# Two gated cross-attention layers, each followed by a routed mixture-of-experts feed-forward

A Trainium2 kernel in raw Bass, and a series of changes to it. Each change is traced through the code, then its result is given.

The kernel keeps the token rows in `x_sb`, in tiles of 128 rows, and passes them through cross-attention, a routed expert stage with a shared expert, a second, quantised cross-attention, and a second expert stage. Each engine has its own program: the tensor engine multiplies and transposes into the eight banks of `PS`, the scalar engine evaluates activations and makes rounded copies, the Vector engine does the arithmetic and normalisation, and the other queues move and split weights. The helpers `steps`, `blocks` and `tiles` peel some steps in Python, run a hardware `Fori` loop with a register `base`, and finish with a trailing Python loop. Order between engines comes only from counting semaphores, awaited by plain `wait_ge` calls or by `at_least` as `base + n`, and from `meet` between phases. Inside one engine `drain()` separates a write from a dependent read.

## The inputs

The reference program's inputs, by name, type and shape:

~~~text
x: float32 [8, 256, 256]
ctx_2048: float32 [8, 64, 256]
g_xattn: float32 [2]
g_ffn: float32 [2]
L0_xattn_Wq: float32 [256, 256]
L0_xattn_Wg: float32 [256, 256]
L0_xattn_bg: float32 [256]
L0_xattn_Wkv: float32 [512, 256]
L0_xattn_Wo: float32 [256, 256]
L0_ffn_router_w: float32 [8, 256]
L0_ffn_w_gate: float32 [8, 256, 176]
L0_ffn_w_up: float32 [8, 256, 176]
L0_ffn_w_down: float32 [8, 176, 256]
L0_ffn_sw_gate: float32 [256, 704]
L0_ffn_sw_up: float32 [256, 704]
L0_ffn_sw_down: float32 [704, 256]
L0_ffn_shared_gate_w: float32 [256]
L1_xattn_Wq: float32 [256, 256]
L1_xattn_bq: float32 [256]
L1_xattn_Wkv: float32 [256, 512]
L1_xattn_bkv: float32 [512]
L1_xattn_Wp: float32 [256, 256]
L1_xattn_bp: float32 [256]
L1_ffn_router_w: float32 [16, 256]
L1_ffn_gate_w: float32 [16, 176, 256]
L1_ffn_up_w: float32 [16, 176, 256]
L1_ffn_down_w: float32 [16, 256, 176]
L1_ffn_shared_gate_w: float32 [704, 256]
L1_ffn_shared_up_w: float32 [704, 256]
L1_ffn_shared_down_w: float32 [256, 704]
L1_ffn_se_gate_w: float32 [1, 256]
~~~

## The kernel

This version passes the check below. Parts that the changes do not touch are left out, as marked.

~~~python
from contextlib import ExitStack
import concourse.bass as bass
from concourse import mybir
F32 = mybir.dt.float32
F16 = mybir.dt.float16
I32 = mybir.dt.int32
U32 = mybir.dt.uint32
ACT = mybir.ActivationFunctionType
ALU = mybir.AluOpType
AX = mybir.AxisListType.X
P = 128
D = 256
C = D // P
HEADS, HD = 16, 16
MAGIC = 1.5 * 2.0 ** 23
SW = 256.0
LN255 = 5.541263545158426
LN_EPS = 1e-5
Z_EPS = 1e-6
HL = ((0, 0), (0, 1), (1, 0))
class Count:
    def __init__(self, sem, start):
        self.sem, self.start = sem, start
def gated_flamingo(nc, a, out, stage=99):
    T = a["x"].shape[0]
    NT = T // P
    CTX = a["ctxT"].shape[1]
    NB = 8
    TB = T // NB
    SB_ = CTX // NB
    KT = CTX // P
    EI = a["dn0"].shape[1]
    EG = 2 * EI
    EC = EI // 2
    SI = a["sdn0"].shape[0]
    SG = 2 * SI
    SCH = SG // P
    SFULL = SI // P
    SREM = SI - SFULL * P
    E = (a["gu0"].shape[0], a["gu1"].shape[0])
    TOPK = (2, 4)
    NS = tuple((T * TOPK[l] + E[l] * (P - 1)) // P for l in range(2))
    xs = [nc.dram_tensor(f"expert_in_{l}", [NS[l] * P, D], F32, kind="Internal").ap() for l in range(2)]
    ys = [nc.dram_tensor(f"expert_out_{l}", [NS[l] * P, D], F32, kind="Internal").ap() for l in range(2)]
    with ExitStack() as ctx:
        def sb(name, shape, dt=F32):
            return ctx.enter_context(nc.sbuf_tensor("sb_" + name, shape, dt))
        def sem(name):
            return ctx.enter_context(nc.semaphore(name))
        PS = ctx.enter_context(nc.psum_tensor("PS", [P, 8, 512], F32))
# ... lines 51 to 65 left out
        EXP_COLS = 16 * (2 * C * EG + 2 * 2 * D)
# ... lines 67 to 69 left out
        GU = (region[:, half:half + 8 * 4 * EG // 1].rearrange("p (e h c n) -> p e h c n", e=8, h=2, c=C),
              region[:, 0:16 * 4 * EG].rearrange("p (e h c n) -> p e h c n", e=16, h=2, c=C))
        DN = (region[0:EC, half + 8 * 4 * EG:EXP_COLS].rearrange("p (e h c n) -> p e h c n", e=8, h=2, c=2),
# ... lines 73 to 77 left out
        KV = xnT[:, :, :, :].rearrange("p h c t -> p h (c t)").rearrange(
# ... lines 79 to 129 left out
        block = ctx.enter_context(nc.Block())
        def steps(eng, total, unroll, lead, tail, fn):
            rounds = (total - lead - tail) // unroll
            for s in range(lead):
                fn(0, s)
            with eng.Fori(0, rounds) as i:
                for s in range(unroll):
                    fn(i * unroll, lead + s)
            for s in range(lead + rounds * unroll, total):
                fn(0, s)
        def at_least(eng, s, base, n):
            if isinstance(base, int) and base + n <= 0:
                return
            if isinstance(s, Count):
                s, n = s.sem, n + s.start
            if isinstance(base, int):
                if base + n > 0:
                    eng.wait_ge(s, base + n)
            else:
                eng.wait_ge(s, base + n)
        def meet(eng, n):
            eng.drain().then_inc(phase, 1)
            eng.wait_ge(phase, 3 * n)
        w0f, w1f, ctxf = reg32[:, 0:2560], reg32[:, 2560:4608], reg32[:, 4608:5632]
        rwf = [reg32[:, 5632:5632 + C * 9], reg32[:, 5664:5664 + C * 17]]
        def inside(base, s, lo, hi):
            return not isinstance(base, int) or lo <= base + s < hi
        def bc(ap, n):
            return ap.unsqueeze(len(ap.shape)).broadcast_to(list(ap.shape) + [n])
# ... lines 159 to 168 left out
        def stats(t):
            xt = x_sb[:, t, :] if isinstance(t, int) else x_sb[:, t, :].rearrange("p o d -> p (o d)")
            m = mv[:, t, :] if isinstance(t, int) else mv[:, t, :].rearrange("p o d -> p (o d)")
            nc.vector.bn_stats(bst[:, :], xt)
            nc.vector.drain()
            nc.vector.bn_aggr(mv1[:, :], bst[:, :])
            nc.vector.drain()
            nc.vector.tensor_copy(m, mv1[:, :])
        def stats_end(n):
            nc.vector.drain()
            nc.vector.tensor_scalar(ve[:, :], mv[:, :, 1], LN_EPS, None, ALU.add).then_inc(stats_ready, 1)
        def mm3(out_, lhs, rhs, more=False, begun=False):
            for c in range(C):
                for n, (i, j) in enumerate(HL):
                    last = nc.tensor.matmul(out_, lhs(i, c), rhs(j, c), start=(c == 0 and n == 0 and not begun),
                                            stop=(c == C - 1 and n == 2 and not more))
            return last
        KSH = SFULL + 1
        BLK = T // 512
        def both(name, *first):
            s = sem(name)
            return Count(s, 0), Count(s, first[0])
# ... lines 191 to 224 left out
        def route_pe(pe, l):
            n = E[l] + 1
            for t in range(NT + 1):
# ... lines 228 to 234 left out
                if t >= 1:
# ... lines 236 to 239 left out
                    mm3(PS[:, 2 + (t - 1) % 2, 0:n], lambda i, c: xnT[:, i, c, (t - 1) * P:t * P],
                        lambda j, c: rw[l][:, j, c, :]).then_inc(r_lg[l].sem, 1)
            at_least(pe, r_sel[l], 0, 1)
            cnt = PS[:, 0, 0:(NT + 1) * E[l]]
# ... lines 244 to 250 left out
        def route_act(act, l):
            for t in range(NT):
                at_least(act, r_xT[l], 0, t + 1)
                nc.scalar.activation(xnT[:, 0, :, t * P:(t + 1) * P],
                                     PS[:, t % 2, 0:D].rearrange("p (c n) -> p c n", c=C), ACT.Copy).then_inc(r_xh[l].sem, 1)
            at_least(act, r_shift[l], 0, 1)
            nc.scalar.activation(ex[:, :, 0:E[l]], ex[:, :, 0:E[l]], ACT.Exp)
            nc.scalar.activation(sm[:, 1, :], lg[:, :, E[l]], ACT.Exp, scale=-1.0).then_inc(r_exp[l].sem, 1)
            meet(act, 3 + 5 * l)
        def route_dve(dve, l):
            n, k_ = E[l], TOPK[l]
            dve.wait_ge(rstd_ready, 2 + 2 * l)
            for t in range(NT + 2):
                if t < NT:
                    nc.vector.tensor_scalar(xnf[:, t, :], x_sb[:, t, :], mv[:, t, 0:1], rstd[:, t:t + 1],
                                            ALU.subtract, ALU.mult).then_inc(r_xn[l].sem, 1)
                if 1 <= t <= NT:
                    at_least(dve, r_xh[l], 0, t)
                    s = slice((t - 1) * P, t * P)
                    nc.vector.tensor_tensor(xnT[:, 1, :, s], PS[:, (t - 1) % 2, 0:D].rearrange("p (c n) -> p c n", c=C),
                                            xnT[:, 0, :, s], ALU.subtract).then_inc(r_xl[l].sem, 1)
                if t >= 2:
                    at_least(dve, r_lg[l], 0, t - 1)
# ... lines 274 to 276 left out
            L = lg[:, :, 0:n]
            nc.vector.tensor_reduce(sm[:, 0, :], L, AX, ALU.max)
            dve.drain()
            nc.vector.tensor_tensor(ex[:, :, 0:n], L, bc(sm[:, 0, :], n), ALU.subtract).then_inc(r_shift[l].sem, 1)
            for t in range(0, NT, 4):
                gt = wk1[:, 0:2].rearrange("p a b -> p (a b)")[:, 0:4 * n * n].rearrange("p (t e f) -> p t e f", t=4, e=n)
# ... lines 283 to 295 left out
            R = rank[:, :, 0:n]
            nc.vector.tensor_scalar(selm[:, 0:NT, 0:n], R, float(k_), None, ALU.is_lt).then_inc(r_sel[l].sem, 1)
            at_least(dve, r_exp[l], 0, 1)
            hot = wk1[:, 0:2].rearrange("p a b -> p (a b)")[:, 0:NT * n].rearrange("p (t e) -> p t e", e=n)
# ... lines 300 to 348 left out
        def tile_rows(ap, base, s):
            v = ap.rearrange("(t p) d -> t p d", p=P)
            return v[base + s] if isinstance(base, int) else \
                v[bass.ds(base + s, 1), :, :].rearrange("o p d -> (o p) d")
        def ffn_dma(sp, l):
            at_least(sp, scattered[l], 0, 16 * NT * TOPK[l])
            def slot_tile(base, s):
                u = s % 2
                if inside(base, s, 0, NS[l]):
# ... lines 358 to 363 left out
        def ffn_pool(pl, l):
            at_least(pl, r_slots[l], 0, 1)
            pl.wait_ge(zeroed[l], 16)
            for t in range(NT):
                for k in range(TOPK[l]):
                    nc.gpsimd.indirect_dma_start(xs[l][:, :], bass.IndirectOffsetOnAxis(ap=slotu[:, k, t:t + 1], axis=0),
                                                 xnf[:, t, :], None).then_inc(scattered[l].sem, 16)
            for u in range(2):
                at_least(pl, e_st[l][u], 0, 16 * ((NS[l] + 1 - u) // 2))
# ... lines 373 to 379 left out
        def ffn_pe(pe, l):
            pe.wait_ge(shared_ready[l], 1)
            def shared_step(base, s):
                u, k, b = s % 2, s % KSH, s // KSH
                q6 = base * KSH
                if inside(base, b, 0, BLK):
                    at_least(pe, s_h[l], q6, s - 1)
                    lo_ = (base + b) * 512 if isinstance(base, int) else None
                    rhs = (lambda j, c: xnT[:, j, c, lo_:lo_ + 512]) if lo_ is not None else \
                        (lambda j, c: xnT[:, j, c, bass.ds(base * 512 + b * 512, 512)])
                    for h in range(2 if k < SFULL else 1):
                        last = mm3(PS[:, 2 * u + h, :], lambda i, c: sgu[:, i, c, (2 * k + h) * P:(2 * k + h + 1) * P], rhs)
                    last.then_inc(s_gu[l].sem, 1)
                if inside(base, s, 1, 10 ** 6):
                    kd, v = (s - 1) % KSH, (s - 1) % 2
                    r = P if kd < SFULL else SREM
                    at_least(pe, s_hh[l], q6, s)
                    at_least(pe, s_hl[l], q6, s)
                    if kd == 0:
                        at_least(pe, s_accr[l], base, (s - 1) // KSH)
                    for i in range(4):
                        for n, (h, j) in enumerate(HL):
                            last = nc.tensor.matmul(PS[:, 4 + i, 0:D], wkh[0:r, 2 * h + v, i * P:(i + 1) * P],
                                                    sdn[0:r, j, kd, :], start=(kd == 0 and n == 0),
                                                    stop=(kd == KSH - 1 and n == 2))
                    last.then_inc(s_d[l].sem, 1)
# ... lines 406 to 410 left out
            def transposes(base, s):
                at_least(pe, e_ld[l][s % 2], base * 8, 16 * (s // 2 + 1))
                at_least(pe, e_xl[l], base, s - 1)
                for c in range(C):
                    last = nc.tensor.transpose(PS[:, s % 2, c * P:(c + 1) * P], xg[:, s % 2, c * P:(c + 1) * P], idf[:, :])
                last.then_inc(e_xT[l].sem, 1)
            def expert(base, s):
                j = slice(base + s, base + s + 1) if isinstance(base, int) else bass.ds(base + s, 1)
                return pe.value_load(texp[0:1, j], min_val=0, max_val=E[l] - 1)
            def slot_tile(base, s):
                u = s % 2
                if inside(base, s, 0, NS[l]):
# ... lines 423 to 426 left out
                    mm3(PS[:, 2 + u, 0:EG], lambda i, c: wkh[:, u, i * D + c * P:i * D + (c + 1) * P],
                        lambda h, c: GU[l][:, bass.ds(e, 1), h, c, :].rearrange("p o n -> p (o n)")).then_inc(e_gu[l].sem, 1)
                    if inside(base, s, 0, NS[l] - 1):
                        transposes(base, s + 1)
                if inside(base, s, 1, NS[l] + 1):
# ... lines 432 to 436 left out
                    mm3(PS[:, 6 + v, 0:D], lambda i, c: wkh[0:EC, 2 + v, i * D + c * P:i * D + (c + 1) * P],
                        lambda h, c: DN[l][:, bass.ds(e, 1), h, c, :].rearrange("p o n -> p (o n)")).then_inc(e_d[l].sem, 1)
                if inside(base, s, 0, NS[l]):
                    at_least(pe, e_h[l], base, s + 1)
                    at_least(pe, e_hl[l], base, s - 1)
                    for c in range(C):
                        last = nc.tensor.transpose(PS[0:EC, 4 + u, c * P:(c + 1) * P],
                                                   wk1[:, 2 + u, c * EC:(c + 1) * EC], idf[:, :])
                    last.then_inc(e_hT[l].sem, 1)
            transposes(0, 0)
            steps(pe, NS[l] + 1, 2, 2, 2, slot_tile)
            pe.drain().then_inc(experts_used, 1)
            meet(pe, 5 + 5 * l)
        def blocks(eng, fn):
            fn(0, 0)
            with eng.Fori(0, BLK - 1) as i:
                for s in range(1, KSH + 1):
                    fn(i, s)
            for s in range(1, KSH + 1):
                if s < KSH:
                    fn(BLK - 1, s)
            fn_last(fn)
        def fn_last(fn):
            fn(BLK - 1, KSH)
        def ffn_act(act, l):
            def shared_step(base, s):
                u, k, b = s % 2, s % KSH, s // KSH
                q6 = base * KSH
                if inside(base, b, 0, BLK):
                    r = P if k < SFULL else SREM
                    at_least(act, s_gu[l], q6, s + 1)
                    at_least(act, s_h[l], q6, s - 1)
                    nc.scalar.activation(wk1[0:r, u, :], PS[0:r, 2 * u, :], ACT.Silu, scale=1 / SW).then_inc(s_silu[l].sem, 1)
                    at_least(act, s_h[l], q6, s + 1)
                    at_least(act, s_d[l], q6, s - 1)
                    nc.scalar.activation(wkh[0:r, u, :], wk1[0:r, 2 + u, :], ACT.Copy).then_inc(s_hh[l].sem, 1)
            blocks(act, shared_step)
            meet(act, 4 + 5 * l)
            def high_x(base, s):
                at_least(act, e_xT[l], base, s + 1)
                at_least(act, e_gu[l], base, s - 1)
                nc.scalar.activation(wkh[:, s % 2, 0:D], PS[:, s % 2, 0:D], ACT.Copy).then_inc(e_xh[l].sem, 1)
            def slot_tile(base, s):
                u = s % 2
                at_least(act, e_gu[l], base, s + 1)
                at_least(act, e_h[l], base, s - 1)
                nc.scalar.activation(wk1[:, u, 0:EI], PS[:, 2 + u, 0:EI], ACT.Silu, scale=1 / SW).then_inc(e_silu[l].sem, 1)
                if inside(base, s, 0, NS[l] - 1):
                    high_x(base, s + 1)
                at_least(act, e_hT[l], base, s + 1)
                at_least(act, e_d[l], base, s - 1)
                nc.scalar.activation(wkh[0:EC, 2 + u, 0:D], PS[0:EC, 4 + u, 0:D], ACT.Copy).then_inc(e_hh[l].sem, 1)
            high_x(0, 0)
            steps(act, NS[l], 2, 2, 1, slot_tile)
            meet(act, 5 + 5 * l)
        def ffn_dve(dve, l):
            def shared_out(base, b):
                at_least(dve, s_d[l], base * KSH, (b + 1) * KSH)
                for i in range(4):
                    if isinstance(base, int):
                        t = 4 * (base + b) + i
                        xt, g = x_sb[:, t, :], sgate[:, t:t + 1]
                    else:
                        t = bass.ds(base * 4 + (4 * b + i), 1)
                        xt, g = x_sb[:, t, :].rearrange("p o d -> p (o d)"), sgate[:, t]
                    last = nc.vector.scalar_tensor_tensor(xt, PS[:, 4 + i, 0:D], g, xt, ALU.mult, ALU.add)
                last.then_inc(s_accr[l].sem, 1)
            def shared_step(base, s):
                u, k, b = s % 2, s % KSH, s // KSH
                q6 = base * KSH
                if k == 1 and inside(base, b, 1, 10 ** 6) and s > KSH:
                    shared_out(base, b - 1)
                if inside(base, b, 0, BLK):
                    r = P if k < SFULL else SREM
                    at_least(dve, s_silu[l], q6, s + 1)
                    at_least(dve, s_hh[l], q6, s - 1)
                    up = PS[0:r, 2 * u + 1, :] if k < SFULL else PS[SREM:2 * SREM, 2 * u, :]
                    nc.vector.scalar_tensor_tensor(wk1[0:r, 2 + u, :], up, 1 / SW, wk1[0:r, u, :],
                                                   ALU.mult, ALU.mult).then_inc(s_h[l].sem, 1)
                    at_least(dve, s_hh[l], q6, s + 1)
                    at_least(dve, s_d[l], q6, s - 1)
                    nc.vector.tensor_tensor(wkh[0:r, 2 + u, :], wk1[0:r, 2 + u, :], wkh[0:r, u, :],
                                            ALU.subtract).then_inc(s_hl[l].sem, 1)
            shared_step(0, 0)
            shared_step(0, 1)
            with dve.Fori(0, BLK - 1) as i:
                for s in range(2, KSH + 2):
                    shared_step(i, s)
            for s in range(2, KSH):
                shared_step(BLK - 1, s)
            shared_out(BLK - 1, 0)
            meet(dve, 4 + 5 * l)
            def low_x(base, s):
                at_least(dve, e_xh[l], base, s + 1)
                at_least(dve, e_gu[l], base, s - 1)
                nc.vector.tensor_tensor(wkh[:, s % 2, D:2 * D], PS[:, s % 2, 0:D], wkh[:, s % 2, 0:D],
                                        ALU.subtract).then_inc(e_xl[l].sem, 1)
            def slot_tile(base, s):
                u = s % 2
                if inside(base, s, 0, NS[l]):
# ... lines 537 to 544 left out
                    at_least(dve, e_d[l], base, s)
                    at_least(dve, e_st[l][v], base * 8, 16 * ((s - 1) // 2))
                    nc.vector.tensor_copy(xg[:, 2 + v, :], PS[:, 6 + v, 0:D]).then_inc(e_y[l].sem, 1)
                if inside(base, s, 0, NS[l]):
                    at_least(dve, e_hh[l], base, s + 1)
                    at_least(dve, e_d[l], base, s - 1)
                    nc.vector.tensor_tensor(wkh[0:EC, 2 + u, D:2 * D], PS[0:EC, 4 + u, 0:D], wkh[0:EC, 2 + u, 0:D],
                                            ALU.subtract).then_inc(e_hl[l].sem, 1)
            low_x(0, 0)
            steps(dve, NS[l] + 1, 2, 2, 2, slot_tile)
            for n in range(NT * TOPK[l]):
                t, k, r = n // TOPK[l], n % TOPK[l], n % 6
                at_least(dve, c_ld[l][r], 0, 16 * (n // 6 + 1))
                dve.drain()
                nc.vector.scalar_tensor_tensor(x_sb[:, t, :], xg[:, 4 + r, :], wsel[:, k, t:t + 1], x_sb[:, t, :],
                                               ALU.mult, ALU.add).then_inc(c_used[l].sem, 1)
                if k == TOPK[l] - 1 and l == 0:
                    dve.drain()
                    stats(t)
# ... lines 564 to 573 left out
        PAIRS = HEADS // 2
        NQ = NT * PAIRS
# ... lines 576 to 592 left out
        def attn1_keys_pe(pe):
# ... lines 594 to 597 left out
            for t in range(KT):
                mm3(PS[:, t, 0:D], lambda i, c: ctxT[:, i, c, t * P:(t + 1) * P],
                    lambda j, c: wa1[:, j, c, D:2 * D]).then_inc(p_k, 1)
            pe.wait_ge(p_vq, 1)
            for m in range(C):
# ... lines 603 to 614 left out
        def attn1_keys_act(act):
            act.wait_ge(p_vT, 1)
            for m in range(C):
                last = nc.scalar.activation(Vi[:, :, m * P:(m + 1) * P],
                                            PS[:, 6 + m, :].bitcast(F16)[:, 0:CTX].rearrange("p (t n) -> p t n", n=P),
                                            ACT.Copy)
            last.then_inc(p_vd, 1)
            act.wait_ge(p_zero, 1)
            for t in range(KT):
                act.wait_ge(p_kT, t + 1)
                for f in range(4):
                    r = slice(32 * f, 32 * (f + 1))
                    last = nc.scalar.activation(Kg[r, :, f, t * P:(t + 1) * P],
                                                PS[r, 4 + t % 2, :].bitcast(F16)[:, 0:4 * P].rearrange("p (g n) -> p g n", n=P),
                                                ACT.Copy)
                last.then_inc(p_kd, 1)
# ... lines 631 to 643 left out
        def attn1_keys_dve(dve):
# ... lines 645 to 660 left out
            for t in range(KT):
# ... lines 662 to 674 left out
                dve.drain()
                nc.vector.tensor_tensor(kk[:, :, 1, :], k3, kk[:, :, 0, :], ALU.subtract).then_inc(p_kq, 1)
        def row_of(base, s, ap):
            if isinstance(base, int):
                return ap[:, base + s]
            v = ap[:, bass.ds(base + s, 1)]
            return v if len(ap.shape) == 2 else v.rearrange("p o d -> p (o d)")
        def attn1_pe(pe):
            attn1_keys_pe(pe)
            meet(pe, 6)
            def queries(tb, ts):
                at_least(pe, q_xn, tb, ts + 1)
                at_least(pe, q_xl, tb, ts)
                for c in range(C):
                    last = nc.tensor.transpose(PS[:, 6, c * P:(c + 1) * P], q_row[:, c * P:(c + 1) * P], idf[:, :])
                last.then_inc(q_xT, 1)
                at_least(pe, q_xl, tb, ts + 1)
                at_least(pe, q_xh, tb, ts + 1)
                mm3(PS[:, 7, 0:D], lambda i, c: q_hl[:, i, c * P:(c + 1) * P],
                    lambda j, c: wa1[:, j, c, 0:D]).then_inc(q_ps, 1)
            def query_transposes(tb, ts):
                at_least(pe, q_int, tb, ts + 1)
                for g in range(4):
                    last = nc.tensor.transpose(PS[:, 7, :].bitcast(F16)[:, g * P:(g + 1) * P],
                                               q_i[:, g * P:(g + 1) * P], idh[:, :])
                last.then_inc(q_T, 1)
            def logits(base, s):
                tb, ts, pair, u = base, s // PAIRS, s % PAIRS, s % 2
                b8 = base * PAIRS
                if pair == 0:
                    at_least(pe, q_ready, tb, ts + 1)
                at_least(pe, h_exp, b8, s - 1)
                at_least(pe, h_max, b8, s - 1)
                for h in range(2):
                    head = 2 * pair + h
                    last = nc.tensor.matmul(PS[:, 2 * u + h, :], q_iT[ts % 2][:, head // 4, :], Kpad[:, head, :],
                                            start=True, stop=True)
                last.then_inc(h_qk, 1)
            def values(base, s):
                b8, u = base * PAIRS, s % 2
                at_least(pe, h_int, b8, s + 1)
                at_least(pe, h_pc, b8, s - 1)
                bank = PS[:, 4 + u, :].bitcast(F16)
                for h in range(2):
                    for k in range(KT):
                        last = nc.tensor.transpose(bank[:, (h * KT + k) * P:(h * KT + k + 1) * P],
                                                   h_p[u][:, h, k * P:(k + 1) * P], idh[:, :])
                last.then_inc(h_pT, 1)
            def weighted(base, s):
                b8, u, pair = base * PAIRS, s % 2, s % PAIRS
                at_least(pe, h_pc, b8, s + 1)
                if pair == 0:
                    at_least(pe, o_norm, base, s // PAIRS)
                pt = h_T[u].rearrange("p a b -> p (a b)")
                for h in range(2):
                    head = 2 * pair + h
                    for k in range(KT):
                        last = nc.tensor.matmul(PS[:, 6, D + head * HD:D + (head + 1) * HD],
                                                pt[:, (h * KT + k) * P:(h * KT + k + 1) * P],
                                                Vi[:, k, head * HD:(head + 1) * HD], start=(k == 0), stop=(k == KT - 1))
                last.then_inc(h_pv, 1)
            def output_transposes(tb, ts):
                at_least(pe, o_norm, tb, ts + 1)
                for c in range(C):
                    last = nc.tensor.transpose(PS[:, 7, c * P:(c + 1) * P], o_n[:, c * P:(c + 1) * P], idf[:, :])
                last.then_inc(o_T, 1)
            def project(tb, ts):
                at_least(pe, o_hi, tb, ts + 1)
                at_least(pe, o_lo, tb, ts + 1)
                at_least(pe, o_x, tb, ts)
                mm3(PS[:, 7, D:2 * D], lambda i, c: o_hl[:, i, c * P:(c + 1) * P],
                    lambda j, c: wa1[:, j, c, 3 * D:4 * D]).then_inc(o_y, 1)
            def step(base, s):
                ts, pair = s // PAIRS, s % PAIRS
                if inside(base * PAIRS, s, 0, NQ):
                    logits(base, s)
                if inside(base * PAIRS, s, 1, NQ + 1):
                    values(base, s - 1)
                if inside(base * PAIRS, s, 2, NQ + 2):
                    weighted(base, s - 2)
                if inside(base, ts, 1, NT + 1):
                    if pair == 2:
                        output_transposes(base, ts - 1)
                    if pair == 3:
                        project(base, ts - 1)
                if inside(base, ts, 0, NT - 1):
                    if pair == 4:
                        queries(base, ts + 1)
                    if pair == 6:
                        query_transposes(base, ts + 1)
            queries(0, 0)
            query_transposes(0, 0)
            tiles(pe, step)
            meet(pe, 7)
        def tiles(eng, step):
            for s in range(PAIRS):
                step(0, s)
            n = (NT - 3) // 2
            with eng.Fori(0, n) as i:
                for s in range(PAIRS, 3 * PAIRS):
                    step(i * 2, s)
            for s in range(PAIRS, (NT - 2 * n) * PAIRS + 4):
                step(2 * n, s)
        def attn1_act(act):
            attn1_keys_act(act)
            meet(act, 6)
            def queries(tb, ts):
                at_least(act, q_xT, tb, ts + 1)
                at_least(act, q_ps, tb, ts)
                nc.scalar.activation(q_hl[:, 0, :], PS[:, 6, 0:D], ACT.Copy).then_inc(q_xh, 1)
            def query_copies(tb, ts):
                at_least(act, q_T, tb, ts + 1)
                nc.scalar.activation(q_iT[ts % 2].rearrange("p g n -> p (g n)"), PS[:, 7, :].bitcast(F16)[:, 0:2 * D],
                                     ACT.Copy).then_inc(q_ready, 1)
            def exponentials(base, s):
                b8, u, pair = base * PAIRS, s % 2, s % PAIRS
                v = (s // PAIRS) % 2
                at_least(act, h_max, b8, s + 1)
                at_least(act, h_int, b8, s - 1)
                for h in range(2):
                    head = 2 * pair + h
                    last = nc.scalar.activation(h_e[u][:, h, :], PS[:, 2 * u + h, :], ACT.Exp, bias=h_nb[u][:, h:h + 1],
                                                scale=q_s[v][:, head:head + 1], accum_out=o_sum[v][:, head:head + 1])
                last.then_inc(h_exp, 1)
            def copies(base, s):
                b8, u = base * PAIRS, s % 2
                at_least(act, h_pT, b8, s + 1)
                at_least(act, h_pv, b8, s - 1)
                nc.scalar.activation(h_T[u].rearrange("p a b -> p (a b)"), PS[:, 4 + u, :].bitcast(F16),
                                     ACT.Copy).then_inc(h_pc, 1)
            def output_high(tb, ts):
                at_least(act, o_T, tb, ts + 1)
                at_least(act, o_y, tb, ts)
                for c in range(C):
                    last = nc.scalar.activation(o_hl[:, 0, c * P:(c + 1) * P], PS[:, 7, c * P:(c + 1) * P], ACT.Copy,
                                                scale=sv[:, c:c + 1])
                last.then_inc(o_hi, 1)
            def step(base, s):
                ts, pair = s // PAIRS, s % PAIRS
                if inside(base * PAIRS, s, 0, NQ):
                    exponentials(base, s)
                if inside(base * PAIRS, s, 1, NQ + 1):
                    copies(base, s - 1)
                if inside(base, ts, 1, NT + 1) and pair == 2:
                    output_high(base, ts - 1)
                if inside(base, ts, 0, NT - 1):
                    if pair == 4:
                        queries(base, ts + 1)
                    if pair == 6:
                        query_copies(base, ts + 1)
            queries(0, 0)
            query_copies(0, 0)
            tiles(act, step)
            meet(act, 7)
        def attn1_dve(dve):
            attn1_keys_dve(dve)
            meet(dve, 6)
            dve.wait_ge(rstd_ready, 3)
            def queries(tb, ts):
                at_least(dve, q_xT, tb, ts)
                nc.vector.tensor_scalar(q_row, row_of(tb, ts, x_sb), row_of(tb, ts, mv)[:, 0:1],
                                        row_of(tb, ts, rstd)[:, 0:1] if not isinstance(tb, int) else rstd[:, tb + ts:tb + ts + 1],
                                        ALU.subtract, ALU.mult).then_inc(q_xn, 1)
            def queries_low(tb, ts):
                at_least(dve, q_xh, tb, ts + 1)
                at_least(dve, q_ps, tb, ts)
                nc.vector.tensor_tensor(q_hl[:, 1, :], PS[:, 6, 0:D], q_hl[:, 0, :], ALU.subtract).then_inc(q_xl, 1)
            def query_integers(tb, ts):
                v = ts % 2
                at_least(dve, q_ps, tb, ts + 1)
                nc.vector.scalar_tensor_tensor(q_f, PS[:, 7, 0:D], 1 / SW, bq[:, :], ALU.mult, ALU.add)
                dve.drain()
                at_least(dve, h_exp, tb * PAIRS, (ts - 1) * PAIRS)
                quantise(dve, q_f, q_t, q_s[v], small[:, 0], HEADS, 0.25)
                nc.vector.tensor_scalar(q_ns[v], q_s[v], -1.0, None, ALU.mult)
                at_least(dve, q_T, tb, ts)
                nc.vector.tensor_scalar(q_i.rearrange("p (h i d) -> p h i d", i=2, d=HD),
                                        q_t.rearrange("p (h d) -> p h d", d=HD).unsqueeze(2).broadcast_to([P, HEADS, 2, HD]),
                                        MAGIC, -MAGIC, ALU.add, ALU.add).then_inc(q_int, 1)
            def maxima(base, s):
                b8, u, pair = base * PAIRS, s % 2, s % PAIRS
                v = (s // PAIRS) % 2
                at_least(dve, h_qk, b8, s + 1)
                at_least(dve, h_exp, b8, s - 1)
                nc.vector.tensor_reduce(h_mx[u], PS[:, 2 * u:2 * u + 2, :], AX, ALU.max)
                dve.drain()
                nc.vector.tensor_tensor(h_nb[u], h_mx[u], q_ns[v][:, 2 * pair:2 * pair + 2], ALU.mult)
                dve.drain()
                nc.vector.tensor_scalar(h_nb[u], h_nb[u], LN255, None, ALU.add).then_inc(h_max, 1)
            def integers(base, s):
                b8, u = base * PAIRS, s % 2
                at_least(dve, h_exp, b8, s + 1)
                at_least(dve, h_pT, b8, s - 1)
                nc.vector.tensor_scalar(h_p[u], h_e[u], MAGIC, -MAGIC, ALU.add, ALU.add).then_inc(h_int, 1)
            def normalised(tb, ts):
                v = ts % 2
                at_least(dve, h_pv, tb * PAIRS, (ts + 1) * PAIRS)
                at_least(dve, o_T, tb, ts)
                nc.vector.reciprocal(small[:, 1], o_sum[v])
                dve.drain()
                nc.vector.tensor_tensor(o_n.rearrange("p (h d) -> p h d", d=HD),
                                        PS[:, 6, D:2 * D].rearrange("p (h d) -> p h d", d=HD), bc(small[:, 1], HD),
                                        ALU.mult).then_inc(o_norm, 1)
            def output_low(tb, ts):
                at_least(dve, o_hi, tb, ts + 1)
                at_least(dve, o_y, tb, ts)
                for c in range(C):
                    last = nc.vector.scalar_tensor_tensor(o_hl[:, 1, c * P:(c + 1) * P], PS[:, 7, c * P:(c + 1) * P],
                                                          sv[:, c:c + 1], o_hl[:, 0, c * P:(c + 1) * P],
                                                          ALU.mult, ALU.subtract)
                last.then_inc(o_lo, 1)
            def update(tb, ts):
                at_least(dve, o_y, tb, ts + 1)
                xt = row_of(tb, ts, x_sb)
                nc.vector.scalar_tensor_tensor(xt, PS[:, 7, D:2 * D], tgw[:, 1:2], xt, ALU.mult, ALU.add)
                dve.drain()
                nc.vector.tensor_tensor(xt, xt, bp[:, :], ALU.add).then_inc(o_x, 1)
                dve.drain()
                nc.vector.bn_stats(bst[:, :], xt)
                dve.drain()
                nc.vector.bn_aggr(mv1[:, :], bst[:, :])
                dve.drain()
                nc.vector.tensor_copy(row_of(tb, ts, mv), mv1[:, :])
            def step(base, s):
                ts, pair = s // PAIRS, s % PAIRS
                if inside(base * PAIRS, s, 0, NQ):
                    maxima(base, s)
                if inside(base * PAIRS, s, 1, NQ + 1):
                    integers(base, s - 1)
                if inside(base, ts, 1, NT + 1):
                    if pair == 2:
                        normalised(base, ts - 1)
                    if pair == 3:
                        output_low(base, ts - 1)
                        update(base, ts - 1)
                if inside(base, ts, 0, NT - 1):
                    if pair == 3:
                        queries(base, ts + 1)
                    if pair == 4:
                        queries_low(base, ts + 1)
                    if pair == 5:
                        query_integers(base, ts + 1)
            queries(0, 0)
            queries_low(0, 0)
            query_integers(0, 0)
            tiles(dve, step)
            stats_end(3)
            meet(dve, 7)
        @block.sync
        def _(sp):
# ... lines 925 to 945 left out
            def load(slot, rounds, src, cols, rows=P):
                at_least(sp, stg_split[slot], *rounds)
                sp.dma_start(stg[0:rows, slot, 0:cols].rearrange("p (c n) -> p c n", n=src.shape[-1]), src)\
                    .then_inc(stg_loaded[slot], 16)
# ... lines 950 to 958 left out
                def two_experts(base, s):
                    for k in range(2):
                        e = base * 2 + 2 * s + k if isinstance(base, int) else bass.ds(base * 2 + (2 * s + k), 1)
                        ge = a[f"gu{l}"][e] if isinstance(base, int) else a[f"gu{l}"][e, :, :].rearrange("o h n -> (o h) n")
                        de = a[f"dn{l}"][e] if isinstance(base, int) else a[f"dn{l}"][e, :, :].rearrange("o h n -> (o h) n")
                        load(2 * k, (base, r0 + 2 + s), ge.rearrange("(c p) n -> p c n", c=C), 2 * EG)
                        load(2 * k + 1, (base, r0 + 2 + s), de.rearrange("(c p) n -> p c n", c=2), 2 * D, EC)
# ... lines 966 to 980 left out
        def split_on_pool(pl, slot, seen, cols, hi, lo, rows=P):
            pl.wait_ge(stg_loaded[slot], seen)
            w = stg[0:rows, slot, 0:cols]
            s = swb[0:rows, 0:1].broadcast_to([rows, cols])
            nc.gpsimd.tensor_tensor(hi, w, s, ALU.mult)
            nc.gpsimd.tensor_tensor(w, w, s, ALU.mult)
            pl.drain()
            return nc.gpsimd.tensor_tensor(lo, w, hi, ALU.subtract).then_inc(stg_split[slot], 1)
        def split_layer(pl, l, r0):
            if l == 1:
# ... lines 991 to 1050 left out
        def _(act):
            act.wait_ge(ld_ctx, 16)
            nc.scalar.activation(ctxT[:, 0].rearrange("p c n -> p (c n)"), ctxf, ACT.Copy).then_inc(hi_done, 1)
            act.wait_ge(ld_w0, 16)
            nc.scalar.activation(wa0[:, 0].rearrange("p c n -> p (c n)"), w0f, ACT.Copy, scale=SW).then_inc(hi_done, 1)
            act.wait_ge(ld_w1, 16)
            nc.scalar.activation(wa1[:, 0].rearrange("p c n -> p (c n)"), w1f, ACT.Copy, scale=SW).then_inc(hi_done, 1)
            act.wait_ge(ld_rw, 32)
            for l in range(2):
                nc.scalar.activation(rw[l][:, 0].rearrange("p c n -> p (c n)"), rwf[l], ACT.Copy, scale=SW).then_inc(hi_done, 1)
            act.wait_ge(ld_small, 112)
            nc.scalar.activation(tg[:, :], g4[:, :], ACT.Tanh).then_inc(tg_ready, 1)
            for t in range(KT):
# ... lines 1064 to 1068 left out
                nc.scalar.activation(wk1[:, 2 * u, D:2 * D], PS[:, u, 0:D], ACT.Relu, scale=1 / SW)
                nc.scalar.activation(wkh[:, 2 * u, 0:D], PS[:, u, D:2 * D], ACT.Copy, scale=1 / SW).then_inc(kv_parts, 1)
                act.wait_ge(kv_k, t + 1)
                nc.scalar.activation(wkh[:, 2 * u + 1, 0:D], wk1[:, 2 * u + 1, 0:D], ACT.Copy).then_inc(kv_kh, 1)
                for b in (2 * t, 2 * t + 1):
                    act.wait_ge(sum_f, b + 1)
                    nc.scalar.activation(KV[:, 0, b].rearrange("p m k e -> p (m k e)"), la_t[b % 2],
                                         ACT.Copy).then_inc(sum_hi, 1)
            meet(act, 1)
            if stage >= 1:
                def batch(base, s):
                    u = s % 2
                    if inside(base, s, 0, NB):
                        at_least(act, a_xT, base, s + 1)
                        nc.scalar.activation(la_xh, PS[:, 0, :], ACT.Copy).then_inc(a_xh, 1)
                        at_least(act, a_qg, base, s + 1)
                        at_least(act, a_phi, base, s)
# ... lines 1086 to 1093 left out
                        at_least(act, a_nd, base, s)
                        nc.scalar.activation(la_ph, la_phi, ACT.Copy).then_inc(a_phih, 1)
                    if inside(base, s, 1, NB + 1):
                        at_least(act, a_nd, base, s)
# ... lines 1098 to 1100 left out
                        at_least(act, a_out, base, s - 1)
                        nc.scalar.activation(la_oh, la_og, ACT.Copy).then_inc(a_ogh, 1)
                steps(act, NB + 1, 2, 2, 1, batch)
                meet(act, 2)
# ... lines 1105 to 1115 left out
        def _(dve):
            nc.vector.memset(z_eps[:, :], Z_EPS)
            dve.wait_ge(hi_done, 1)
            nc.vector.tensor_tensor(ctxT[:, 1].rearrange("p c n -> p (c n)"), ctxf,
                                    ctxT[:, 0].rearrange("p c n -> p (c n)"), ALU.subtract).then_inc(lo_done, 1)
            for n, (w, f) in enumerate(((wa0, w0f), (wa1, w1f), (rw[0], rwf[0]), (rw[1], rwf[1]))):
                dve.wait_ge(hi_done, n + 2)
# ... lines 1123 to 1129 left out
            dve.drain()
            nc.vector.tensor_scalar(tg[:, 0:1], tgw[:, 0:1], 0.5, None, ALU.mult).then_inc(tgw_ready, 1)
            dve.wait_ge(const_ready, 2)
            for t in range(KT):
                u = t % 2
                dve.wait_ge(kv_parts, t + 1)
                nc.vector.scalar_tensor_tensor(wk1[:, 2 * u + 1, 0:D], wk1[:, 2 * u, 0:D], 1.0, wk1[:, 2 * u, D:2 * D],
                                               ALU.min, ALU.add).then_inc(kv_k, 1)
                nc.vector.scalar_tensor_tensor(wkh[:, 2 * u, D:2 * D], PS[:, u, D:2 * D], 1 / SW, wkh[:, 2 * u, 0:D],
                                               ALU.mult, ALU.subtract)
# ... lines 1140 to 1227 left out
            def keys_values(t):
                last = mm3(PS[:, t % 2, :], lambda i, c: ctxT[:, i, c, t * P:(t + 1) * P],
                           lambda j, c: wa0[:, j, c, 2 * D:4 * D])
                last.then_inc(kv_ps, 1)
# ... lines 1232 to 1310 left out
_INS = ["x", "ctxT", "wa0", "wa1", "rw0", "rw1", "gu0", "gu1", "dn0", "dn1", "sgu0", "sgu1", "sdn0", "sdn1",
# ... lines 1312 to 1337 left out
def kernel(**inputs):
# ... lines 1339 to 1343 left out
    aps = {k: nc.dram_tensor(k, v.shape, _mybir.dt.from_np(v.dtype), kind="ExternalInput").ap()
           for k, v in arrays.items()}
    shape = inputs["x"].shape
    out = nc.dram_tensor("out", (shape[0] * shape[1], shape[2]), _mybir.dt.float32, kind="ExternalOutput").ap()
# ... lines 1348 to 1351 left out
~~~

## The check

Each version is built for the chip and then run in the instruction-level simulator with its race detector on. The run must end, and the outputs must be finite and agree with the reference within bounds. A version can fail by a data race (a PSUM bank conflict among them), a semaphore race, a deadlock, NaN or inf, wrong values, a read of memory that it has not written, or a refusal by the build. The simulator fills memory that was never written with NaN and refuses most reads of bytes that still belong to an earlier tile.

## Change 1, to the kernel above

~~~diff
--- before.py
+++ after.py
@@ -140,6 +140,7 @@
         def at_least(eng, s, base, n):
             if isinstance(base, int) and base + n <= 0:
                 return
+            assert isinstance(base, int) or n > 0, "a wait on a register's value has to be positive"
             if isinstance(s, Count):
                 s, n = s.sem, n + s.start
             if isinstance(base, int):
@@ -444,20 +445,17 @@
                                                    wk1[:, 2 + u, c * EC:(c + 1) * EC], idf[:, :])
                     last.then_inc(e_hT[l].sem, 1)
             transposes(0, 0)
-            steps(pe, NS[l] + 1, 2, 2, 2, slot_tile)
+            steps(pe, NS[l] + 1, 2, 3, 2, slot_tile)
             pe.drain().then_inc(experts_used, 1)
             meet(pe, 5 + 5 * l)
         def blocks(eng, fn):
             fn(0, 0)
+            fn(0, 1)
             with eng.Fori(0, BLK - 1) as i:
-                for s in range(1, KSH + 1):
+                for s in range(2, KSH + 2):
                     fn(i, s)
-            for s in range(1, KSH + 1):
-                if s < KSH:
-                    fn(BLK - 1, s)
-            fn_last(fn)
-        def fn_last(fn):
-            fn(BLK - 1, KSH)
+            for s in range(2, KSH + 1):
+                fn(BLK - 1, s)
         def ffn_act(act, l):
             def shared_step(base, s):
                 u, k, b = s % 2, s % KSH, s // KSH
@@ -517,13 +515,7 @@
                     at_least(dve, s_d[l], q6, s - 1)
                     nc.vector.tensor_tensor(wkh[0:r, 2 + u, :], wk1[0:r, 2 + u, :], wkh[0:r, u, :],
                                             ALU.subtract).then_inc(s_hl[l].sem, 1)
-            shared_step(0, 0)
-            shared_step(0, 1)
-            with dve.Fori(0, BLK - 1) as i:
-                for s in range(2, KSH + 2):
-                    shared_step(i, s)
-            for s in range(2, KSH):
-                shared_step(BLK - 1, s)
+            blocks(dve, shared_step)
             shared_out(BLK - 1, 0)
             meet(dve, 4 + 5 * l)
             def low_x(base, s):
@@ -551,7 +543,7 @@
                     nc.vector.tensor_tensor(wkh[0:EC, 2 + u, D:2 * D], PS[0:EC, 4 + u, 0:D], wkh[0:EC, 2 + u, 0:D],
                                             ALU.subtract).then_inc(e_hl[l].sem, 1)
             low_x(0, 0)
-            steps(dve, NS[l] + 1, 2, 2, 2, slot_tile)
+            steps(dve, NS[l] + 1, 2, 3, 2, slot_tile)
             for n in range(NT * TOPK[l]):
                 t, k, r = n // TOPK[l], n % TOPK[l], n % 6
                 at_least(dve, c_ld[l][r], 0, 16 * (n // 6 + 1))
@@ -767,13 +759,13 @@
             tiles(pe, step)
             meet(pe, 7)
         def tiles(eng, step):
-            for s in range(PAIRS):
+            for s in range(2 * PAIRS):
                 step(0, s)
             n = (NT - 3) // 2
             with eng.Fori(0, n) as i:
-                for s in range(PAIRS, 3 * PAIRS):
+                for s in range(2 * PAIRS, 4 * PAIRS):
                     step(i * 2, s)
-            for s in range(PAIRS, (NT - 2 * n) * PAIRS + 4):
+            for s in range(2 * PAIRS, (NT - 2 * n) * PAIRS + 4):
                 step(2 * n, s)
         def attn1_act(act):
             attn1_keys_act(act)
@@ -858,9 +850,10 @@
                 at_least(dve, h_exp, b8, s - 1)
                 nc.vector.tensor_reduce(h_mx[u], PS[:, 2 * u:2 * u + 2, :], AX, ALU.max)
                 dve.drain()
-                nc.vector.tensor_tensor(h_nb[u], h_mx[u], q_ns[v][:, 2 * pair:2 * pair + 2], ALU.mult)
-                dve.drain()
-                nc.vector.tensor_scalar(h_nb[u], h_nb[u], LN255, None, ALU.add).then_inc(h_max, 1)
+                for h in range(2):
+                    last = nc.vector.tensor_scalar(h_nb[u][:, h:h + 1], h_mx[u][:, h:h + 1],
+                                                   q_ns[v][:, 2 * pair + h:2 * pair + h + 1], LN255, ALU.mult, ALU.add)
+                last.then_inc(h_max, 1)
             def integers(base, s):
                 b8, u = base * PAIRS, s % 2
                 at_least(dve, h_exp, b8, s + 1)
~~~

The change adds an assertion to `at_least`, peels more iterations ahead of the `Fori` loops in `steps` calls, `blocks` and `tiles`, and computes `h_nb` in `maxima` with one `tensor_scalar` per head. Two things are to be checked: whether the peeled, looped and trailing parts together run every step exactly once with positive register-based waits, and whether `h_max` rises only after both columns of `h_nb` are correct.

In `steps`, a lead of 3 runs 0 to 2, trip i runs 2i + 3 and 2i + 4, and the trailing loop starts at `lead + rounds * unroll`. `blocks` runs 0 and 1, then i * KSH + 2 to i * KSH + KSH + 1, then on to BLK * KSH; for the Vector engine that last index fails `inside(base, b, 0, BLK)` and adds nothing. `tiles` runs 0 to 15, then 16i + 16 to 16i + 31, then 16n + 16 to 8 * NT + 3. Nothing is repeated or missed. The printed loop constants that the shorter peels left at zero are now positive, among them 16 for `e_st` at s = 3, 1 for `s_h` at s = 2, 1 for `o_T` in `normalised(base, 1)`.

After the `tensor_reduce` stands `dve.drain()`, so both `tensor_scalar` instructions read finished maxima and compute `h_mx` times `q_ns` plus `LN255` for their own column. The increment sits on the second. The Trainium skill's page "PSUM — Partial Sum Buffer" states that VectorE's queue is strict FIFO and that an attached update fires on completion, so `h_max` rises once, behind both columns.

Verdict: it passes the check.

Result: the version passed the check.

## Change 2, on top of change 1

~~~diff
--- before.py
+++ after.py
@@ -850,10 +850,9 @@
                 at_least(dve, h_exp, b8, s - 1)
                 nc.vector.tensor_reduce(h_mx[u], PS[:, 2 * u:2 * u + 2, :], AX, ALU.max)
                 dve.drain()
-                for h in range(2):
-                    last = nc.vector.tensor_scalar(h_nb[u][:, h:h + 1], h_mx[u][:, h:h + 1],
-                                                   q_ns[v][:, 2 * pair + h:2 * pair + h + 1], LN255, ALU.mult, ALU.add)
-                last.then_inc(h_max, 1)
+                nc.vector.tensor_tensor(h_nb[u], h_mx[u], q_ns[v][:, 2 * pair:2 * pair + 2], ALU.mult)
+                dve.drain()
+                nc.vector.tensor_scalar(h_nb[u], h_nb[u], LN255, None, ALU.add).then_inc(h_max, 1)
             def integers(base, s):
                 b8, u = base * PAIRS, s % 2
                 at_least(dve, h_exp, b8, s + 1)
~~~

The change replaces the two per-head `tensor_scalar` instructions in `maxima` with one `tensor_tensor` multiply over both heads, a drain, and an in-place `tensor_scalar` that adds `LN255`. Two things are to be checked: whether the in-place addition reads the finished product in `h_nb[u]`, and whether `h_max` is incremented once per step, only when both columns hold the bias that `exponentials` reads.

The `tensor_tensor` takes the two columns of `h_mx[u]` and the two of `q_ns[v][:, 2 * pair:2 * pair + 2]`, and writes both columns of `h_nb[u]`. One `dve.drain()` stands between it and the `tensor_reduce` that fills `h_mx[u]`, another between it and the `tensor_scalar` that reads `h_nb[u]`. By the Trainium skill's page "PSUM — Partial Sum Buffer", a drain waits for the engine to go fully idle, so the product has landed before the addition reads it. The addition's input and output are the same access pattern, so each element only replaces itself.

`then_inc(h_max, 1)` now appears once, on the addition, which covers both columns. Step s therefore raises `h_max` to s + 1, the value that `exponentials` waits for before it takes `h_nb[u][:, h:h + 1]` as its bias. The stored value is still the maximum times `q_ns` plus `LN255`. Before `maxima` rewrites `h_nb[u]`, its wait on `h_exp` at s - 1 has covered `exponentials` of step s - 2, the preceding user of that buffer.

Verdict: it passes the check.

Result: the version passed the check.

## Change 3, to the kernel above

~~~diff
--- before.py
+++ after.py
@@ -767,7 +767,7 @@
             tiles(pe, step)
             meet(pe, 7)
         def tiles(eng, step):
-            for s in range(PAIRS):
+            for s in range(2 * PAIRS):
                 step(0, s)
             n = (NT - 3) // 2
             with eng.Fori(0, n) as i:
~~~

The change lengthens the first Python loop of `tiles` from `PAIRS` to `2 * PAIRS` steps and leaves the `Fori` loop and the trailing loop as they were. Two things are to be checked: whether the three loops of `tiles` together run every step exactly once, and whether the semaphore counts that the `Fori` body waits for match the increments made by then.

The peeled loop now runs steps 0 to 15. The `Fori` body still runs 16i + 8 to 16i + 23, and the trailing loop still starts at 16n + 8. Steps 8 to 15 are therefore run twice, the second time in the first trip, where the register base is 0.

Each step raises `h_qk`, `h_max` and `h_exp` by one, so the peeled steps alone bring each to 16 (`h_int`, one step behind, to 15), and the first trip's waits ask for eight less than its order needs. There, `maxima` of step 8 reads banks 0 and 1, and its wait for `h_qk` at 9 is already met. `logits` of step 8 writes those banks again but waits only for `q_ready` at 2 and for `h_exp` and `h_max` at 7. Before it, the last peeled step waited for `h_int` at 15, which reaches `integers` of step 14, the Vector instruction in front of that `maxima`, and no further.

Nothing orders the matmul into bank 0 behind that `tensor_reduce`, and the Trainium skill's page "PSUM — Partial Sum Buffer" calls such a pair a collision. Step 11 would also repeat `update` for tile 0, later in the order.

Verdict: it fails with a data race.

Result: the version failed with a data race.

~~~text
PsumBankConflict: PSUM bank conflict (core 0): PE WRITE(PS) and the earlier DVE READ(PS) both use PSUM bank 0, partitions 0-31, and nothing orders them: the earlier instruction is DVE instruction #772 and engine PE is only synchronized with DVE instructions through #771. Two engines may not access one 2048-byte PSUM bank within the same 32-partition quadrant at the same time, reads included and whether or not their bytes overlap (here partitions 0-127 on DVE and 0-127 on PE): the bank is one single-ported RAM per partition and the hardware does not arbitrate. On trn2 the NEFF runs to completion and NRT reports TRAINIUM_NC_ERROR_TYPE_PSUM_COLLISION (NRT_EXEC_COMPLETED_WITH_ERR, code 1004), a colliding read can return corrupted data and a colliding Activation or DVE write is mostly dropped; measured for every pairing of a PE write, an Activation read or write and a DVE read or write in one block, clean across quadrants and across banks. Order the two with a semaphore wait, or put them on different banks. (neuron-cc's scheduler fences such pairs, in a pass concourse does not run; Tile serializes the accesses to each PSUM bank.)
[cut]
~~~

## Change 4, on top of change 2

~~~diff
--- before.py
+++ after.py
@@ -140,7 +140,6 @@
         def at_least(eng, s, base, n):
             if isinstance(base, int) and base + n <= 0:
                 return
-            assert isinstance(base, int) or n > 0, "a wait on a register's value has to be positive"
             if isinstance(s, Count):
                 s, n = s.sem, n + s.start
             if isinstance(base, int):
@@ -445,7 +444,7 @@
                                                    wk1[:, 2 + u, c * EC:(c + 1) * EC], idf[:, :])
                     last.then_inc(e_hT[l].sem, 1)
             transposes(0, 0)
-            steps(pe, NS[l] + 1, 2, 3, 2, slot_tile)
+            steps(pe, NS[l] + 1, 2, 2, 2, slot_tile)
             pe.drain().then_inc(experts_used, 1)
             meet(pe, 5 + 5 * l)
         def blocks(eng, fn):
@@ -543,7 +542,7 @@
                     nc.vector.tensor_tensor(wkh[0:EC, 2 + u, D:2 * D], PS[0:EC, 4 + u, 0:D], wkh[0:EC, 2 + u, 0:D],
                                             ALU.subtract).then_inc(e_hl[l].sem, 1)
             low_x(0, 0)
-            steps(dve, NS[l] + 1, 2, 3, 2, slot_tile)
+            steps(dve, NS[l] + 1, 2, 2, 2, slot_tile)
             for n in range(NT * TOPK[l]):
                 t, k, r = n // TOPK[l], n % TOPK[l], n % 6
                 at_least(dve, c_ld[l][r], 0, 16 * (n // 6 + 1))
@@ -759,13 +758,13 @@
             tiles(pe, step)
             meet(pe, 7)
         def tiles(eng, step):
-            for s in range(2 * PAIRS):
+            for s in range(PAIRS):
                 step(0, s)
             n = (NT - 3) // 2
             with eng.Fori(0, n) as i:
-                for s in range(2 * PAIRS, 4 * PAIRS):
+                for s in range(PAIRS, 3 * PAIRS):
                     step(i * 2, s)
-            for s in range(2 * PAIRS, (NT - 2 * n) * PAIRS + 4):
+            for s in range(PAIRS, (NT - 2 * n) * PAIRS + 4):
                 step(2 * n, s)
         def attn1_act(act):
             attn1_keys_act(act)
~~~

The change removes the assertion from `at_least` and returns the two `steps` calls and `tiles` to shorter peeled starts, keeping the shared `blocks` helper. Two things are to be checked: whether register-based waits whose constant is zero, such as `e_st` in `slot_tile`, still express the intended order, and whether the three loops of `tiles` run every step exactly once.

Without the assertion a register wait becomes `eng.wait_ge(s, base + n)` for any n. In the Vector engine's `slot_tile` the loop starts at s = 2, where the `e_st` constant is 16 * ((2 - 1) // 2) = 0. Trip i then waits for `base * 8` = 16i above the semaphore's start. It handles slot 2i + 1, and i earlier slots share its parity, each worth 16 counts, as the totals in `ffn_pool` show. At i = 0 no store precedes it and the wait is met at once. In `tiles`, `normalised(base, 0)` likewise waits for `o_T` at 2i, one increment for every tile before tile 2i. The zero is the correct constant in both.

`tiles` runs 0 to 7, trip i runs 16i + 8 to 16i + 23, and the trailing loop runs 16n + 8 to 8 * NT + 3: contiguous, without overlap. `steps` with a lead of 2 runs 0 and 1, then 2i + 2 and 2i + 3, then the rest from 2 + 2 * rounds. `blocks` keeps 0, 1, KSH indices per trip, and the remainder up to BLK * KSH.

Verdict: it passes the check.

Result: the version passed the check.

## Change 5, on top of change 1

~~~diff
--- before.py
+++ after.py
@@ -676,12 +676,12 @@
             meet(pe, 6)
             def queries(tb, ts):
                 at_least(pe, q_xn, tb, ts + 1)
-                at_least(pe, q_xl, tb, ts)
+                at_least(pe, o_x, tb, ts - 2)
                 for c in range(C):
-                    last = nc.tensor.transpose(PS[:, 6, c * P:(c + 1) * P], q_row[:, c * P:(c + 1) * P], idf[:, :])
+                    last = nc.tensor.transpose(PS[:, 7, c * P:(c + 1) * P], q_row[:, c * P:(c + 1) * P], idf[:, :])
                 last.then_inc(q_xT, 1)
+            def query_products(tb, ts):
                 at_least(pe, q_xl, tb, ts + 1)
-                at_least(pe, q_xh, tb, ts + 1)
                 mm3(PS[:, 7, 0:D], lambda i, c: q_hl[:, i, c * P:(c + 1) * P],
                     lambda j, c: wa1[:, j, c, 0:D]).then_inc(q_ps, 1)
             def query_transposes(tb, ts):
@@ -727,35 +727,39 @@
                 last.then_inc(h_pv, 1)
             def output_transposes(tb, ts):
                 at_least(pe, o_norm, tb, ts + 1)
+                at_least(pe, q_ready, tb, min(ts + 3, NT - tb) if isinstance(tb, int) else ts + 3)
                 for c in range(C):
                     last = nc.tensor.transpose(PS[:, 7, c * P:(c + 1) * P], o_n[:, c * P:(c + 1) * P], idf[:, :])
                 last.then_inc(o_T, 1)
             def project(tb, ts):
                 at_least(pe, o_hi, tb, ts + 1)
                 at_least(pe, o_lo, tb, ts + 1)
-                at_least(pe, o_x, tb, ts)
-                mm3(PS[:, 7, D:2 * D], lambda i, c: o_hl[:, i, c * P:(c + 1) * P],
+                mm3(PS[:, 7, 0:D], lambda i, c: o_hl[:, i, c * P:(c + 1) * P],
                     lambda j, c: wa1[:, j, c, 3 * D:4 * D]).then_inc(o_y, 1)
             def step(base, s):
                 ts, pair = s // PAIRS, s % PAIRS
-                if inside(base * PAIRS, s, 0, NQ):
-                    logits(base, s)
+                if inside(base * PAIRS, s, 0, NQ - 1):
+                    logits(base, s + 1)
                 if inside(base * PAIRS, s, 1, NQ + 1):
                     values(base, s - 1)
                 if inside(base * PAIRS, s, 2, NQ + 2):
                     weighted(base, s - 2)
+                if inside(base, ts, 0, NT - 1):
+                    if pair == 1:
+                        queries(base, ts + 1)
+                    if pair == 3:
+                        query_products(base, ts + 1)
+                    if pair == 5:
+                        query_transposes(base, ts + 1)
                 if inside(base, ts, 1, NT + 1):
-                    if pair == 2:
+                    if pair == 6:
                         output_transposes(base, ts - 1)
-                    if pair == 3:
+                    if pair == 7:
                         project(base, ts - 1)
-                if inside(base, ts, 0, NT - 1):
-                    if pair == 4:
-                        queries(base, ts + 1)
-                    if pair == 6:
-                        query_transposes(base, ts + 1)
             queries(0, 0)
+            query_products(0, 0)
             query_transposes(0, 0)
+            logits(0, 0)
             tiles(pe, step)
             meet(pe, 7)
         def tiles(eng, step):
@@ -765,7 +769,7 @@
             with eng.Fori(0, n) as i:
                 for s in range(2 * PAIRS, 4 * PAIRS):
                     step(i * 2, s)
-            for s in range(2 * PAIRS, (NT - 2 * n) * PAIRS + 4):
+            for s in range(2 * PAIRS, (NT - 2 * n + 1) * PAIRS + 1):
                 step(2 * n, s)
         def attn1_act(act):
             attn1_keys_act(act)
@@ -773,7 +777,7 @@
             def queries(tb, ts):
                 at_least(act, q_xT, tb, ts + 1)
                 at_least(act, q_ps, tb, ts)
-                nc.scalar.activation(q_hl[:, 0, :], PS[:, 6, 0:D], ACT.Copy).then_inc(q_xh, 1)
+                nc.scalar.activation(q_hl[:, 0, :], PS[:, 7, 0:D], ACT.Copy).then_inc(q_xh, 1)
             def query_copies(tb, ts):
                 at_least(act, q_T, tb, ts + 1)
                 nc.scalar.activation(q_iT[ts % 2].rearrange("p g n -> p (g n)"), PS[:, 7, :].bitcast(F16)[:, 0:2 * D],
@@ -807,13 +811,13 @@
                     exponentials(base, s)
                 if inside(base * PAIRS, s, 1, NQ + 1):
                     copies(base, s - 1)
-                if inside(base, ts, 1, NT + 1) and pair == 2:
+                if inside(base, ts, 0, NT - 1):
+                    if pair == 1:
+                        queries(base, ts + 1)
+                    if pair == 5:
+                        query_copies(base, ts + 1)
+                if inside(base, ts, 1, NT + 1) and pair == 6:
                     output_high(base, ts - 1)
-                if inside(base, ts, 0, NT - 1):
-                    if pair == 4:
-                        queries(base, ts + 1)
-                    if pair == 6:
-                        query_copies(base, ts + 1)
             queries(0, 0)
             query_copies(0, 0)
             tiles(act, step)
@@ -830,7 +834,7 @@
             def queries_low(tb, ts):
                 at_least(dve, q_xh, tb, ts + 1)
                 at_least(dve, q_ps, tb, ts)
-                nc.vector.tensor_tensor(q_hl[:, 1, :], PS[:, 6, 0:D], q_hl[:, 0, :], ALU.subtract).then_inc(q_xl, 1)
+                nc.vector.tensor_tensor(q_hl[:, 1, :], PS[:, 7, 0:D], q_hl[:, 0, :], ALU.subtract).then_inc(q_xl, 1)
             def query_integers(tb, ts):
                 v = ts % 2
                 at_least(dve, q_ps, tb, ts + 1)
@@ -879,7 +883,7 @@
             def update(tb, ts):
                 at_least(dve, o_y, tb, ts + 1)
                 xt = row_of(tb, ts, x_sb)
-                nc.vector.scalar_tensor_tensor(xt, PS[:, 7, D:2 * D], tgw[:, 1:2], xt, ALU.mult, ALU.add)
+                nc.vector.scalar_tensor_tensor(xt, PS[:, 7, 0:D], tgw[:, 1:2], xt, ALU.mult, ALU.add)
                 dve.drain()
                 nc.vector.tensor_tensor(xt, xt, bp[:, :], ALU.add).then_inc(o_x, 1)
                 dve.drain()
@@ -897,15 +901,16 @@
                 if inside(base, ts, 1, NT + 1):
                     if pair == 2:
                         normalised(base, ts - 1)
-                    if pair == 3:
+                    if pair == 7:
                         output_low(base, ts - 1)
-                        update(base, ts - 1)
+                if inside(base, ts, 2, NT + 2) and pair == 0:
+                    update(base, ts - 2)
                 if inside(base, ts, 0, NT - 1):
-                    if pair == 3:
+                    if pair == 0:
                         queries(base, ts + 1)
+                    if pair == 2:
+                        queries_low(base, ts + 1)
                     if pair == 4:
-                        queries_low(base, ts + 1)
-                    if pair == 5:
                         query_integers(base, ts + 1)
             queries(0, 0)
             queries_low(0, 0)
~~~

The change moves query and projection work to `PS[:, 7, 0:D]` on all three engines, reschedules it within the tile, issues `logits` one step ahead and runs `update` later. Two things are to be checked: whether every writer of `PS[:, 7, 0:D]` waits until the previous contents have been read, and whether the reordered waits can always be met through the last `update` in `tiles`.

Bank 7 has five writers per tile ts. `queries(base, ts + 1)` waits for `o_x` at ts - 1, raised by `update(base, ts - 2)`, which reads the preceding `project`. For ts = 0 and 1 that count is not positive; there `logits` at pair 0 of tile ts, issued before, has waited for `q_ready` at ts + 1, behind the read in `query_copies`. `query_products` waits for `q_xl`, and `queries_low` had waited for `q_xh`, so both readers are done. `query_transposes` waits for `q_int`, behind the read in `query_integers`. `output_transposes` waits for `q_ready` at ts + 2, capped at NT, so `query_copies` has read the bank; once no query remains, `o_norm` comes from `normalised`, drained and behind `update(base, ts - 2)`. `project` waits for `o_hi` and `o_lo`.

The producers come in time: `q_xn` at pair 0 for pair 1, `q_xl` at 2 for 3, `q_int` at 4 for 5, `q_ready` at 5 for 6, and `o_lo` at 7 from `o_hi` at 6. `maxima` of step s needs `h_qk` at s + 1, supplied by the tensor engine's step s - 1. The trailing loop ends at step 8 * (NT + 1), where ts is NT + 1 and pair is 0: `update` of tile NT - 1, behind its `project` one step earlier.

Verdict: it passes the check.

Result: the version passed the check.

## Change 6, on top of change 5

~~~diff
--- before.py
+++ after.py
@@ -769,7 +769,7 @@
             with eng.Fori(0, n) as i:
                 for s in range(2 * PAIRS, 4 * PAIRS):
                     step(i * 2, s)
-            for s in range(2 * PAIRS, (NT - 2 * n + 1) * PAIRS + 1):
+            for s in range(2 * PAIRS, (NT - 2 * n) * PAIRS + 4):
                 step(2 * n, s)
         def attn1_act(act):
             attn1_keys_act(act)
~~~

The change shortens the trailing loop of `tiles`, so that it ends at `(NT - 2 * n) * PAIRS + 4` instead of `(NT - 2 * n + 1) * PAIRS + 1`. Two things are to be checked: whether every wait issued in the remaining steps has its matching increment on another engine, and whether `update` runs for every tile of `x_sb` and `mv` before `stats_end(3)`.

All three engines call the same `tiles`, so all stop at the same step. With base 2n, the last s is (NT - 2 * n) * 8 + 3, which is global step 8 * NT + 3: ts = NT, pair 3. `weighted` of the last head pair runs at step NQ + 1, `normalised` of tile NT - 1 at pair 2 finds `h_pv` at 8 * NT, and `update` of tile NT - 2 at pair 0 finds `o_y` from the `project` at ts = NT - 1, pair 7. Every wait that remains has its increment, and no engine blocks.

For tile NT - 1, `output_transposes` and `output_high` belong to pair 6 of ts = NT, and `project` and `output_low` to pair 7. Its `update` belongs to pair 0 of ts = NT + 1. None of these steps is issued.

Thus `x_sb[:, NT - 1, :]` never receives the attention output or `bp`, and its row of `mv` keeps the statistics from before the attention. `stats_end(3)` takes that row as it is, and the second expert stage continues from the unmodified rows, so the final 128 rows carry wrong values.

Verdict: it gives wrong values.

Result: the version gave wrong values.

~~~text
output 0 (8, 256, 256): relative error 1.222e-01 (under 2e-2 is asked for); farthest at (7, 205, 14): 20.33652687072754 for 2.8307995796203613
~~~

## Change 7, on top of change 5

~~~diff
--- before.py
+++ after.py
@@ -727,7 +727,6 @@
                 last.then_inc(h_pv, 1)
             def output_transposes(tb, ts):
                 at_least(pe, o_norm, tb, ts + 1)
-                at_least(pe, q_ready, tb, min(ts + 3, NT - tb) if isinstance(tb, int) else ts + 3)
                 for c in range(C):
                     last = nc.tensor.transpose(PS[:, 7, c * P:(c + 1) * P], o_n[:, c * P:(c + 1) * P], idf[:, :])
                 last.then_inc(o_T, 1)
~~~

The change removes the wait on `q_ready` from `output_transposes`, which leaves the wait on `o_norm` ahead of its writes to bank 7 of `PS`. Two things are to be checked: whether `query_copies` has finished reading `PS[:, 7, :]` before `output_transposes` writes there, and whether `logits` reads each `q_iT` buffer only after `query_copies` has filled it.

`query_copies` reads `PS[:, 7, :].bitcast(F16)[:, 0:2 * D]`, 512 half words, which are fp32 columns 0 to 255. `output_transposes` writes columns 0 to 255 of the same bank. The first meeting is tile step ts = 1: at step 13 (pair 5) the tensor engine issues `query_transposes(base, 2)` and the scalar engine `query_copies(base, 2)`; at step 14 (pair 6) comes `output_transposes(base, 0)`.

Before that write, step 14 of the tensor engine waits for `h_exp` and `h_max` at 14, `h_int` at 14, `h_pc` at 13 and `o_norm` at 1. On the scalar engine's step 13, `exponentials` of 13 and `copies` of 12 both precede `query_copies`, so these counts reach only the instruction in front of it. `o_norm` came at pair 2. Nothing covers the read, and the tensor engine can write bank 7 while the scalar engine is reading it.

The `q_iT` buffer is safe: `logits` of step 16, issued at step 15, still waits for `q_ready` at 3. That wait stands behind `output_transposes` in the tensor engine's program and cannot protect the bank.

Verdict: it fails with a data race.

Result: the version failed with a data race.

~~~text
PsumBankConflict: PSUM bank conflict (core 0): PE WRITE(PS) and the earlier Activation READ(PS) both use PSUM bank 7, partitions 0-31, and nothing orders them: the earlier instruction is Activation instruction #342 and engine PE is only synchronized with Activation instructions through #341. Two engines may not access one 2048-byte PSUM bank within the same 32-partition quadrant at the same time, reads included and whether or not their bytes overlap (here partitions 0-127 on Activation and 0-127 on PE): the bank is one single-ported RAM per partition and the hardware does not arbitrate. On trn2 the NEFF runs to completion and NRT reports TRAINIUM_NC_ERROR_TYPE_PSUM_COLLISION (NRT_EXEC_COMPLETED_WITH_ERR, code 1004), a colliding read can return corrupted data and a colliding Activation or DVE write is mostly dropped; measured for every pairing of a PE write, an Activation read or write and a DVE read or write in one block, clean across quadrants and across banks. Order the two with a semaphore wait, or put them on different banks. (neuron-cc's scheduler fences such pairs, in a pass concourse does not run; Tile serializes the accesses to each PSUM bank.)
[cut]
~~~

## Change 8, on top of change 5

~~~diff
--- before.py
+++ after.py
@@ -854,10 +854,9 @@
                 at_least(dve, h_exp, b8, s - 1)
                 nc.vector.tensor_reduce(h_mx[u], PS[:, 2 * u:2 * u + 2, :], AX, ALU.max)
                 dve.drain()
-                for h in range(2):
-                    last = nc.vector.tensor_scalar(h_nb[u][:, h:h + 1], h_mx[u][:, h:h + 1],
-                                                   q_ns[v][:, 2 * pair + h:2 * pair + h + 1], LN255, ALU.mult, ALU.add)
-                last.then_inc(h_max, 1)
+                nc.vector.tensor_tensor(h_nb[u], h_mx[u], q_ns[v][:, 2 * pair:2 * pair + 2], ALU.mult)
+                dve.drain()
+                nc.vector.tensor_scalar(h_nb[u], h_nb[u], LN255, None, ALU.add).then_inc(h_max, 1)
             def integers(base, s):
                 b8, u = base * PAIRS, s % 2
                 at_least(dve, h_exp, b8, s + 1)
~~~

The change computes `h_nb` in `maxima` with a `tensor_tensor` multiply over both heads, a drain and an in-place `tensor_scalar` addition, in place of one fused `tensor_scalar` per head. Two things are to be checked: whether `q_ns[v]` holds the current tile's scales whenever `maxima` reads it, and whether `h_max` signals `exponentials` only once the addition to `h_nb[u]` has used the finished product.

`query_integers(base, ts + 1)` runs on the Vector engine at pair 4 of tile ts and writes `q_ns[(ts + 1) % 2]`. `maxima` picks `v = (s // PAIRS) % 2`, and since `base` is 0, `i * 2` or `2 * n`, that parity is the real tile's. Tile ts + 1 is first read at its pair 0, four steps later on the same engine, with `dve.drain()` in every `maxima` between. The other tile using that buffer, ts - 1, had its last `maxima` before tile ts began. For tile 0, `query_integers(0, 0)` comes before `tiles`. The scales are current at every read.

The multiply writes both columns of `h_nb[u]` from two columns of `h_mx[u]` and two of `q_ns[v]`. The `dve.drain()` after it empties the engine before the `tensor_scalar` reads the product, and the addition uses one pattern for input and output. Its completion raises `h_max` to s + 1, which is what `exponentials` awaits. The earlier wait on `h_exp` at s - 1 covers `exponentials` of step s - 2, the previous reader of `h_nb[u]`.

Verdict: it passes the check.

Result: the version passed the check.
